# A change to a kernel

A Trainium2 kernel in raw Bass for eight cores. Each change is traced through the code before it is run; then its result is given, and at the end why.

## The inputs

The reference program's inputs, by name, type and shape, before any split over the cores:

~~~text
L0_attn_x: float32 [4, 1024, 128]
L0_attn_Wq: float32 [128, 128]
L0_attn_Wk: float32 [128, 128]
L0_attn_Wv: float32 [128, 128]
L0_attn_Wo: float32 [128, 128]
L0_attn_bo: float32 [128]
L0_attn_rel_emb: float32 [17]
L0_ffn_W_in: float32 [128, 128]
L0_ffn_b_in: float32 [128]
L0_ffn_W_gate: float32 [128, 8]
L0_ffn_b_gate: float32 [8]
L0_ffn_W1: float32 [8, 128, 512]
L0_ffn_b1: float32 [8, 512]
L0_ffn_W2: float32 [8, 512, 128]
L0_ffn_b2: float32 [8, 128]
L0_ffn_W_out: float32 [128, 128]
L0_ffn_b_out: float32 [128]
~~~

## The kernel

This version passes the check below. Parts that the changes do not touch are left out, as marked.

~~~python
from contextlib import ExitStack
from itertools import islice
import concourse.bass as bass
from concourse import mybir
F32 = mybir.dt.float32
BF16 = mybir.dt.bfloat16
I32 = mybir.dt.int32
ALU = mybir.AluOpType
ACT = mybir.ActivationFunctionType
AXX = mybir.AxisListType.X
P = 128
CORES = 8
BATCH = 4
SEQ = 1024
TILES = SEQ // P
QS = TILES // 2
CHUNK = 512
TPC = CHUNK // P
EXPERTS = 8
HID = 512
HT = HID // P
# ... lines 22 to 33 left out
NEWTON_STEPS = 3
MASKED = -1e30
LOWEST = -3e38
# ... lines 37 to 43 left out
K1, K1_ALL = columns(("ident", P), ("qlo", 1), ("klo", 1), ("klo0", 1), ("qbias", 1),
# ... lines 45 to 47 left out
K1_FIRST, P1_FIRST = K1["shift"].start, P1["w_out"].start
P2, P2_ALL = columns(("bo", P), ("rel", CLIP + 1), ("wv", P),
                     ("wq", GROUPS * P), ("wk", GROUPS * P), ("wo", GROUPS * P))
def consts(padded):
# ... lines 52 to 55 left out
    c[:, K1["ident"]] = np.eye(P)
    c[p, K1["shift"].start + 160 + p] = 1.0
    c[:, K1["neg"]] = np.where(p[None, :] > p[:, None], MASKED, 0.0)
    c[:, K1["qlo"]] = (1.0 * (r == 26) - ((r >= HD) & (r < 2 * HD)))[:, None]
    c[:, K1["qbias"]] = 1.0 * (r == 26)[:, None]
    klo = 1.0 * ((r == 24) | (r == 25)) - ((r >= 2 * HD) & (r < 3 * HD))
    c[:, K1["klo"]] = klo[:, None]
    c[:, K1["klo0"]] = (klo + (MASKED if padded else 0.0) * (r == 26))[:, None]
    c[:, K1["kbias"]] = 1.0 * ((r >= 24) & (r <= 26))[:, None]
    c[:, K1["pad"]] = 1.0 if padded else 0.0
    c[:, K1["order"]] = EXPERTS - np.arange(EXPERTS)
    c[p, K1["head"].start + p // 32] = 1.0
    return c
def build(nc, x, k1, p1, p2, w1, w2, out):
    ctx = ExitStack()
    with ctx:
        def sb(name, shape, dt=F32):
            return ctx.enter_context(nc.sbuf_tensor(name, shape, dt))
        def sem(name):
            return ctx.enter_context(nc.semaphore(name))
        PS = ctx.enter_context(nc.psum_tensor("PS", [P, 8, CHUNK], F32))
        bank = [PS[:, i, :] for i in range(8)]
        X = sb("X", [P, TILES, P])
        c1, par1, par2 = sb("c1", [P, K1_ALL]), sb("par1", [P, P1_ALL]), sb("par2", [P, P2_ALL])
        ident, shift, neg, order = (c1[:, K1[n]] for n in ("ident", "shift", "neg", "order"))
# ... lines 81 to 86 left out
        weights = sb("weights", [P, 4, W_PART], BF16)
        w1_hi, w1_lo = (weights[:, k, :].rearrange("p (e h) -> p e h", e=EXPERTS) for k in (0, 1))
        w2_hi, w2_lo = (weights[:, k, :].rearrange("p (e t d) -> p e t d", e=EXPERTS, t=HT) for k in (2, 3))
        stage_km = sb("stage_km", [P, 2 * W_PART])
# ... lines 91 to 93 left out
        ident_bf, neg_bf = sb("ident_bf", [P, P], BF16), sb("neg_bf", [P, P], BF16)
        b2o, b2_hi, b2_lo = sb("b2o", [PAIR, P]), sb("b2_hi", [PAIR, P], BF16), sb("b2_lo", [PAIR, P], BF16)
        bn, mv = sb("bn", [P, TILES, 6]), sb("mv", [P, TILES, 2])
        rstd, var_eps, newton = sb("rstd", [P, TILES]), sb("var_eps", [P, TILES]), sb("newton", [P, TILES])
        xn = sb("xn", [P, TILES, P])
        t_hi, t_lo = sb("t_hi", [P, SEQ], BF16), sb("t_lo", [P, SEQ], BF16)
        xnT, h32 = sb("xnT", [P, 2, CHUNK]), sb("h32", [P, 2, CHUNK])
        shared = sb("shared", [P, (EXPERTS + HT) * CHUNK])
# ... lines 102 to 110 left out
        mid32 = part_of_shared(2, HT, CHUNK)
        mid_hi, mid_lo = sb("mid_hi", [P, 2, HT, CHUNK], BF16), sb("mid_lo", [P, 2, HT, CHUNK], BF16)
        routeT = sb("routeT", [PAIR, CHUNK], BF16)
        route_pair = sb("route_pair", [P, TILES, PAIR], BF16)
        logits, oh1, oh2, rtmp, route = (sb(n, [P, TILES, EXPERTS]) for n in ("logits", "oh1", "oh2", "rtmp", "route"))
        top1, top2, rt1, rt2 = (sb(n, [P, TILES]) for n in ("top1", "top2", "rt1", "rt2"))
        wq_sc = sb("wq_sc", [P, 2, GROUPS * P])
        wa_hi, wa_lo = sb("wa_hi", [P, 3, GROUPS, P], BF16), sb("wa_lo", [P, 3, GROUPS, P], BF16)
        wv_hi, wv_lo = sb("wv_hi", [P, P], BF16), sb("wv_lo", [P, P], BF16)
        A, A0 = sb("A", [P, BAND]), sb("A0", [P, BAND])
        sq_far, rel_diff, keep = sb("sq_far", [P, 1]), sb("rel_diff", [P, CLIP]), sb("keep", [P, 1])
        msk, m2 = sb("msk", [P, P]), sb("m2", [P, P])
# ... lines 123 to 129 stand in the diff
        RING = 4
        shared_at[0] = 0
        T = part_of_shared(RING, 4, BAND)
        cs, turned = part_of_shared(2, CHUNK), part_of_shared(CHUNK)
        mxp = sb("mxp", [P, RING, 4, 3])
        M4 = sb("M4", [P, RING, P], BF16)
        nmax, nmr = sb("nmax", [P, RING, 4]), sb("nmr", [P, RING, 4])
        PT = sb("PT", [P, RING, 4, P])
        rec = sb("rec", [P, 4 * QS])
# ... lines 139 to 152 left out
        s_scale, s_scaled, s_ahi, s_aw = (sem("attention_" + n) for n in ("scale", "scaled", "hi", "weights_ready"))
        s_out = sem("stored")
        s_last_tile = [sem(f"last_tile{t}_full") for t in range(2)]
        s_last_added = [sem(f"last_tile{t}_added") for t in range(2)]
        s_guess, s_root = sem("root_guessed"), sem("root_ready")
        s_root_chain, s_root_step = sem("root_chain"), sem("root_step")
        def ffn_semaphores(n):
            return {s: sem(f"ffn{n}_{s}") for s in (
                "xn_ready", "tr_full", "xnT_ready", "h_full", "hi_ready", "h32_ready", "lo_ready", "lg_full",
                "lg_ready", "rt_d", "rt_e", "route_ready", "rT_full", "rT_ready", "b2_full", "b2_added",
                "up_full", "mid32_ready", "hi_act", "hi_dve", "lo_dve", "lo_pool", "dn_full", "added")}
# ... lines 164 to 170 stand in the diff
        b_free = [sem(f"attn_b_free{u}") for u in range(2)]
        block = ctx.enter_context(nc.Block())
        chain = [0]
        def gap(dve, ins):
            chain[0] += 1
            count = chain[0]
            ins.then_inc(s_vc, 1)
            yield
            dve.wait_ge(s_vc, count)
        def advance(steps, n):
            for _ in range(n):
                next(steps, None)
        def finish(steps):
            for _ in steps:
                pass
        reader = {3: None, 4: None, 5: None, 6: None, 7: None}
        def wait_bank(pe, b):
            if reader[b] is not None:
                pe.wait_ge(*reader[b])
        BLANKS = (26, 4, 2)
        BLANKS_BEHIND = {1: 5, 2: 4, 3: 4}
        def pe_blank(pe, times):
            blank = route_pair[:].rearrange("p t e -> p (t e)")
            for _ in range(times):
                pe.matmul(bank[3][:, 0:TILES * PAIR], blank[:, 0:P], blank, start=True, stop=True)
        def dve_layer_norm(dve, t0, tiles, xn_ready, root_by_pool=False, step=1):
            ts = slice(t0, t0 + step * (tiles - 1) + 1, step)
            for t in range(t0, t0 + step * tiles, step):
                ins = dve.bn_stats(bn[:, t, :], X[:, t, :])
            yield from gap(dve, ins)
            for t in range(t0, t0 + step * tiles, step):
                ins = dve.bn_aggr(mv[:, t, :], bn[:, t, :])
            yield from gap(dve, ins)
            yield from gap(dve, dve.tensor_scalar(var_eps[:, ts], mv[:, ts, 1], LN_EPS, None, ALU.add))
            guess = dve.tensor_scalar(rstd[:].bitcast(I32)[:, ts], var_eps[:].bitcast(I32)[:, ts], -0.5, ROOT_GUESS,
                                      ALU.mult, ALU.add)
            if root_by_pool:
                guess.then_inc(s_guess, 1)
                yield
# ... lines 210 to 221 stand in the diff
                yield
        def pool_root(pool, n, c):
            ts = tiles_of(n, c)
            pool.wait_ge(s_guess, 1)
            for step in range(NEWTON_STEPS):
                pool.tensor_tensor(newton[:, ts], rstd[:, ts], rstd[:, ts], ALU.mult).then_inc(s_root_chain, 1)
                pool.wait_ge(s_root_chain, 3 * step + 1)
                pool.tensor_tensor(newton[:, ts], newton[:, ts], var_eps[:, ts], ALU.mult).then_inc(s_root_chain, 1)
                pool.wait_ge(s_root_chain, 3 * step + 2)
                pool.tensor_scalar(newton[:, ts], newton[:, ts], -0.5, 1.5, ALU.mult, ALU.add).then_inc(s_root_chain, 1)
                pool.wait_ge(s_root_chain, 3 * step + 3)
                ins = pool.tensor_tensor(rstd[:, ts], rstd[:, ts], newton[:, ts], ALU.mult)
                ins.then_inc(s_root if step == NEWTON_STEPS - 1 else s_root_step, 1)
                if step < NEWTON_STEPS - 1:
                    pool.wait_ge(s_root_step, step + 1)
        def pe_transpose_tiles(pe, b, t0, tiles, xn_ready, seen, tr_full, step=1):
            wait_bank(pe, b)
            for k in range(tiles):
                pe.wait_ge(xn_ready, seen + k + 1)
                ins = pe.matmul(bank[b][:, P * k:P * (k + 1)], xn[:, t0 + step * k, :], ident, start=(k == 0), stop=True,
                                is_transpose=True, skip_group_check=True)
# ... lines 243 to 249 left out
        def act_w1_hi_of(act, e):
            act.wait_ge(s_st1_first if e == 0 else s_st1[0], 16)
            act.activation(weights[:, 0, expert(e)], stage[:, 0, expert(e)], ACT.Identity).then_inc(s_hi, 1)
        def act_w1_hi(act, k):
            act.wait_ge(s_st1[k], 16)
            act.activation(weights[:, 0, piece(k)], stage[:, 0, piece(k)], ACT.Identity).then_inc(s_hi, EPP)
# ... lines 256 to 265 left out
        def pe_fold(pe, e):
# ... lines 267 to 272 left out
            for ht in range(HT):
                ins = pe.matmul(bank[b][:, P * ht:P * (ht + 1)], w2_turned[:, e, ht, :], w_out, start=(ht == 0),
                                stop=True, skip_group_check=True)
            ins.then_inc(s_fold, 1)
            reader[b] = (s_lo2, e + 1)
        def act_fold(act, e):
            act.wait_ge(s_fold, e + 1)
            act.activation(w2_hi[:, e, :, :].rearrange("p t d -> p (t d)"), bank[fold_bank(e)], ACT.Identity,
                           scale=0.5).then_inc(s_hi2, 1)
        def dve_fold(dve, e):
            dve.wait_ge(s_hi2, e + 1)
            dve.scalar_tensor_tensor(out=w2_lo[:, e, :, :].rearrange("p t d -> p (t d)"), in0=bank[fold_bank(e)],
                                     scalar=0.5, in1=w2_hi[:, e, :, :].rearrange("p t d -> p (t d)"),
                                     op0=ALU.mult, op1=ALU.subtract).then_inc(s_lo2, 1)
        B2_BANK = 5
        def pe_fold_bias(pe):
# ... lines 289 to 291 left out
            reader[B2_BANK] = (s_b2sum, 1)
        def act_fold_bias(act):
            act.wait_ge(s_b2sum, 1)
            act.activation(b2_hi[:], b2o[:], ACT.Identity, scale=0.5).then_inc(s_b2hi, 1)
        def dve_fold_bias(dve):
            dve.wait_ge(s_b2full, 1)
            dve.tensor_tensor(b2o[:], bank[B2_BANK][0:PAIR, 0:P], b_out[0:PAIR, :], ALU.add).then_inc(s_b2sum, 1)
        def dve_fold_bias_lo(dve):
            dve.wait_ge(s_b2hi, 1)
            dve.scalar_tensor_tensor(out=b2_lo[:], in0=b2o[:], scalar=0.5, in1=b2_hi[:],
                                     op0=ALU.mult, op1=ALU.subtract).then_inc(s_b2, 1)
# ... lines 303 to 314 left out
        def normed(n, c):
            return sum(tiles for _, tiles in CHUNKS[n][:c + 1])
# ... lines 317 to 325 left out
        def buffer_columns(n, q):
            width = CHUNK // (MID_BUFFERS[n] // 2)
# ... lines 328 to 334 left out
        def wait_part(engine, n, kind, q, k):
            column = {"hi": 2, "lo": 3}[kind]
            who = PARTS[n][k][column]
            mine = [i for i, part in enumerate(PARTS[n]) if part[column] == who]
            engine.wait_ge(F[n][f"{kind}_{who}"], q * len(mine) + mine.index(k) + 1)
        def pe_ffn_transposes(pe, n, c):
# ... lines 341 to 343 left out
            reader[b] = (F[n]["xnT_ready"], c + 1)
        def pe_ffn_hidden(pe, n, c):
# ... lines 346 to 350 left out
            reader[b] = (F[n]["h32_ready"], c + 1)
        def pe_ffn_gate(pe, n, c):
# ... lines 353 to 355 left out
            for k in range(CHUNKS[n][c][1]):
                ins = pe.matmul(bank[b][:, EXPERTS * k:EXPERTS * (k + 1)], h32[:, c, P * k:P * (k + 1)],
                                w_gate, start=(k == 0), stop=True, skip_group_check=True)
            ins.then_inc(F[n]["lg_full"], 1)
            reader[b] = (F[n]["lg_ready"], c + 1)
        def ffn_pe(pe, n):
            f, CH = F[n], len(CHUNKS[n])
            def route_rows(c):
# ... lines 364 to 368 left out
                for k in range(tiles):
                    ins = pe.matmul(bank[7][0:PAIR, P * k:P * (k + 1)], route_pair[:, t0 + step_of(n, c) * k, :], ident_bf[:],
                                    start=(k == 0), stop=True, skip_group_check=True)
                ins.then_inc(f["rT_full"], 1)
                reader[7] = (f["rT_ready"], c + 1)
# ... lines 374 to 414 left out
            def last_down(c, e):
                q = c * EXPERTS + e
                hi, lo = mid_of(mid_hi, n, q, 0, HT), mid_of(mid_lo, n, q, 0, HT)
                for k in range(len(PARTS[n])):
                    wait_part(pe, n, "hi", q, k)
                    wait_part(pe, n, "lo", q, k)
                for t in range(CHUNKS[n][c][1]):
                    wait_bank(pe, 6 + t)
                    o, cols = bank[6 + t][:, P * t:P * (t + 1)], slice(P * t, P * (t + 1))
                    for ht in range(HT):
# ... lines 425 to 427 left out
                        ins = pe.matmul(o, m_l, w2_hi[:, e, ht, :], start=False, stop=(ht == HT - 1),
                                        skip_group_check=True)
                    ins.then_inc(s_last_tile[t], 1)
            def down(c, e):
# ... lines 432 to 435 left out
                hi, lo = mid_of(mid_hi, n, q, 0, HT), mid_of(mid_lo, n, q, 0, HT)
# ... lines 437 to 439 left out
                for k, (first, last, _, _) in enumerate(PARTS[n]):
                    wait_part(pe, n, "hi", q, k)
                    wait_part(pe, n, "lo", q, k)
                    for ht in range(first, last):
                        for t in range(CHUNKS[n][c][1]):
                            o, cols = bank[4 + s][:, P * t:P * (t + 1)], slice(P * t, P * (t + 1))
                            m_h, m_l = hi[:, ht, cols], lo[:, ht, cols]
                            pe.matmul(o, m_h, w2_hi[:, e, ht, :], start=(ht == 0 and t == 0), stop=False,
                                      skip_group_check=True)
                            pe.matmul(o, m_h, w2_lo[:, e, ht, :], start=False, stop=False, skip_group_check=True)
                            ins = pe.matmul(o, m_l, w2_hi[:, e, ht, :], start=False, stop=(ht == HT - 1),
                                            skip_group_check=True)
# ... lines 452 to 498 left out
        def act_ffn_transposed(act, n, c):
            act.wait_ge(F[n]["tr_full"], c + 1)
            act.activation(xnT[:, c, 0:width_of(n, c)], bank[INPUT_BANKS[n, c][0]][:, 0:width_of(n, c)],
                           ACT.Identity).then_inc(F[n]["xnT_ready"], 1)
        def act_ffn_hidden_hi(act, n, c):
            act.wait_ge(F[n]["h32_ready"], c + 1)
            act.activation(t_hi[:, tokens_of(n, c)], h32[:, c, 0:width_of(n, c)],
                           ACT.Identity).then_inc(F[n]["hi_ready"], 1)
# ... lines 507 to 510 left out
        def act_route_exp(act, n, c):
            ts = tiles_of(n, c)
            act.wait_ge(F[n]["rt_d"], c + 1)
            act.activation(rt2[:, ts], rt1[:, ts], ACT.Exp).then_inc(F[n]["rt_e"], 1)
        def ffn_act(act, n):
            f, CH = F[n], len(CHUNKS[n])
            def route_copy(c):
                act.wait_ge(f["rT_full"], c + 1)
                act.activation(routeT[:, 0:width_of(n, c)], bank[7][0:PAIR, 0:width_of(n, c)],
                               ACT.Identity).then_inc(f["rT_ready"], 1)
# ... lines 521 to 529 left out
            for c in range(CH):
                for e in range(EXPERTS):
# ... lines 532 to 536 left out
                    if (n, c, e) == (1, 0, 3):
                        act.wait_ge(s_k2, 16)
                        act.activation(neg_bf[:], neg, ACT.Identity).then_inc(s_bf, 1)
# ... lines 540 to 551 left out
                    for k, (first, last, hi_by, _) in enumerate(PARTS[n]):
# ... lines 553 to 561 left out
                        if n == 2 and hi_by == "act":
                            act.wait_ge(f["mid32_ready"], q * HT + last)
                            act.activation(mid_of(mid_hi, n, q, first, last), units_of(n, c, q, first, last),
                                           ACT.Identity).then_inc(f["hi_act"], 1)
# ... lines 566 to 587 left out
        def dve_ffn_hidden(dve, n, c):
            dve.wait_ge(F[n]["h_full"], c + 1)
            dve.tensor_scalar(h32[:, c, 0:width_of(n, c)], bank[INPUT_BANKS[n, c][1]][:, 0:width_of(n, c)], b_in, None,
                              ALU.add).then_inc(F[n]["h32_ready"], 1)
# ... lines 592 to 601 left out
        def dve_ffn_gate(dve, n, c):
            tiles = CHUNKS[n][c][1]
            dve.wait_ge(F[n]["lg_full"], c + 1)
            dve.tensor_tensor(logits[:, tiles_of(n, c), :],
                              bank[INPUT_BANKS[n, c][2]][:, 0:tiles * EXPERTS].rearrange("p (t e) -> p t e", t=tiles),
                              b_gate.unsqueeze(1).to_broadcast([P, tiles, EXPERTS]),
                              ALU.add).then_inc(F[n]["lg_ready"], 1)
# ... lines 609 to 616 left out
        def route_weights(dve, n, c):
            ts = tiles_of(n, c)
# ... lines 619 to 640 left out
        def ffn_dve(dve, n):
            f, CH = F[n], len(CHUNKS[n])
            def parts(c, e, between, n_between):
# ... lines 644 to 646 left out
                for k, (first, last, hi_by, lo_by) in enumerate(PARTS[n]):
                    hi, lo = mid_of(mid_hi, n, q, first, last), mid_of(mid_lo, n, q, first, last)
                    units = units_of(n, c, q, first, last)
                    if hi_by == "dve":
                        dve.wait_ge(f["mid32_ready"], q * HT + last)
                        dve.tensor_copy(hi, units).then_inc(f["hi_dve"], 1)
                        advance(between, n_between)
                    if lo_by == "dve":
                        wait_part(dve, n, "hi", q, k)
                        dve.tensor_tensor(lo, units, hi, ALU.subtract).then_inc(f["lo_dve"], 1)
                        advance(between, n_between)
            def add(c, e):
                q, (t0, tiles) = c * EXPERTS + e, CHUNKS[n][c]
                if (n, c, e) == (2, 1, EXPERTS - 1):
                    dve.wait_ge(f["added"], q)
                    for k in range(tiles):
                        t = t0 + step_of(n, c) * k
                        dve.wait_ge(s_last_tile[k], 1)
                        dve.scalar_tensor_tensor(out=X[:, t, :], in0=bank[6 + k][:, P * k:P * (k + 1)],
                                                 scalar=route[:, t, e:e + 1], in1=X[:, t, :],
                                                 op0=ALU.mult, op1=ALU.add).then_inc(s_last_added[k], 1)
# ... lines 668 to 671 left out
                for k in range(tiles):
                    t = t0 + step_of(n, c) * k
                    ins = dve.scalar_tensor_tensor(out=X[:, t, :], in0=bank[4 + e % 2][:, P * k:P * (k + 1)],
                                                   scalar=route[:, t, e:e + 1], in1=X[:, t, :],
                                                   op0=ALU.mult, op1=ALU.add)
                ins.then_inc(f["added"], 1)
            def add_bias(c, e):
# ... lines 679 to 682 left out
                dve.tensor_tensor(Xc, bank[6][:, 0:P * tiles].rearrange("p (t d) -> p t d", t=tiles), Xc,
                                  ALU.add).then_inc(f["b2_added"], 1)
# ... lines 685 to 697 left out
            for c in range(CH):
                for e in range(EXPERTS):
# ... lines 700 to 724 left out
                    else:
                        if (c, e) == (0, 2):
                            dve.wait_ge(a["x_added"], LAST_BLOCK + 1)
                            norm = dve_layer_norm(dve, *CHUNKS[2][1], F[2]["xn_ready"], root_by_pool=True, step=step_of(2, 1))
# ... lines 729 to 752 left out
                    if (n, c) == (1, 1):
                        if e == 4:
                            attn_dve_input(dve, 0)
                        if e >= 5:
                            attn_dve_project(dve, 2 * (e - 5))
                    behind = c * EXPERTS + e - DOWN_LAG[n]
                    if behind >= 0:
                        add(*divmod(behind, EXPERTS))
                    if e == ROUTE_AT[n, c] + 1:
                        add_bias(c, e)
                    if (n, c) == (1, 1) and e >= 5:
                        attn_dve_project(dve, 2 * (e - 5) + 1)
            for behind in range(CH * EXPERTS - DOWN_LAG[n], CH * EXPERTS):
                add(*divmod(behind, EXPERTS))
# ... lines 767 to 775 left out
        def dve_band(dve):
            dve.wait_ge(s_p2, 16)
            dve.wait_ge(s_k2, 16)
            yield from gap(dve, dve.tensor_scalar(rel_diff[:], rel[:, 0:CLIP], rel[:, CLIP:CLIP + 1], None,
                                                  ALU.subtract))
            yield from gap(dve, dve.memset(A[:], 0.0))
            for dist in range(CLIP):
                yield from gap(dve, dve.scalar_tensor_tensor(out=A[:, EDGE:], in0=shift[:, 144 + dist:144 + dist + P + CLIP],
                                                             scalar=rel_diff[:, dist:dist + 1], in1=A[:, EDGE:],
                                                             op0=ALU.mult, op1=ALU.add))
            yield from gap(dve, dve.tensor_scalar(A[:], A[:], rel[:, CLIP:CLIP + 1], None, ALU.add))
            dve.tensor_scalar(msk[:], neg, 0.0, None, ALU.is_lt)
            yield from gap(dve, dve.tensor_scalar(m2[:], A[:, P:], -1.0, 1.0, ALU.mult, ALU.add))
            yield from gap(dve, dve.tensor_tensor(m2[:], m2[:], msk[:], ALU.mult))
            yield from gap(dve, dve.tensor_tensor(A[:, P:], A[:, P:], m2[:], ALU.add))
            dve.tensor_copy(A0[:, P:], A[:, P:])
            yield from gap(dve, dve.tensor_scalar(keep[:], c1[:, K1["pad"]], -1.0, 1.0, ALU.mult, ALU.add))
            yield from gap(dve, dve.tensor_scalar(A0[:, 0:P], A[:, 0:P], keep[:], c1[:, K1["pad"]],
                                                  ALU.mult, ALU.add))
        def attention_weight(i):
            return (wq_sc[:, 0, :], wq_sc[:, 1, :], wk)[i]
        def wa_flat(w, i):
            return w[:, i, :, :].rearrange("p g c -> p (g c)")
        def act_attention_weights(act, step):
            if step == 0:
# ... lines 801 to 806 stand in the diff
                act.activation(wq_sc[:, 0, :], wq, ACT.Identity, scale=sq_far[:]).then_inc(s_scaled, 1)
            elif step == 1:
                act.wait_ge(s_scaled, 1)
                act.activation(wa_flat(wa_hi, 0), attention_weight(0), ACT.Identity)
                act.activation(wa_flat(wa_hi, 1), attention_weight(1), ACT.Identity)
            else:
                act.activation(wa_flat(wa_hi, 2), attention_weight(2), ACT.Identity)
                act.activation(wv_hi[:], wv, ACT.Identity).then_inc(s_ahi, 1)
# ... lines 815 to 822 left out
        PROJ = []
        LOWERED = GROUPS - 1
        for g in range(LOWERED):
            PROJ += [(KEY_ODD, g), (FAR, g), (NEAR, g)]
        EVEN = len(PROJ)
        PROJ += [(KEY_EVEN, g) for g in range(GROUPS)]
        LATE = EVEN + 2
        BEHIND = range(6, EVEN)
        KEYS = [i for i, (what, _) in enumerate(PROJ) if what in (KEY_EVEN, KEY_ODD)]
        PROJ_BANKS = (7, 6, 7, 6, 7, 6, 7, 4, 5, 7, 4, 6, 5)
        def proj_bank(i):
            return PROJ_BANKS[i]
        ATTN_INPUT_BANK = (7, 6)
        def attn_pe_input(pe, chunk):
            b = ATTN_INPUT_BANK[chunk]
            pe_transpose_tiles(pe, b, TPC * chunk, TPC, a["xn_ready"], TPC * chunk, a["tr_full"])
            reader[b] = (a["lo_ready"], chunk + 1)
        def attn_act_input(act, chunk):
            act.wait_ge(a["tr_full"], chunk + 1)
            act.activation(t_hi[:, CHUNK * chunk:CHUNK * (chunk + 1)], bank[ATTN_INPUT_BANK[chunk]],
                           ACT.Identity).then_inc(a["hi_ready"], 1)
        def attn_dve_input(dve, chunk):
            cols = slice(CHUNK * chunk, CHUNK * (chunk + 1))
# ... lines 846 to 848 left out
        def attn_pe_project(pe, i):
            what, g = PROJ[i]
            chunk = 1 if what == KEY_EVEN else 0
            cols = slice(CHUNK * chunk, CHUNK * (chunk + 1))
            w = {FAR: 0, NEAR: 1}.get(what, 2)
            b = proj_bank(i)
            if i in (0, EVEN):
                pe.wait_ge(a["hi_ready"], chunk + 1)
                pe.wait_ge(s_aw, 1)
            wait_bank(pe, b)
            pe.matmul(bank[b], wa_hi[:, w, g, :], t_hi[:, cols], start=True, stop=False)
            pe.matmul(bank[b], wa_lo[:, w, g, :], t_hi[:, cols], start=False, stop=False)
# ... lines 861 to 867 stand in the diff
            pe.matmul(bank[k], wa_hi[:, w, LOWERED, :], t_hi[:, 0:CHUNK], start=True, stop=False)
            pe.matmul(bank[k], wa_lo[:, w, LOWERED, :], t_hi[:, 0:CHUNK], start=False, stop=False)
            pe.matmul(bank[k], wa_hi[:, w, LOWERED, :], t_lo[:, 0:CHUNK], start=False,
                      stop=True).then_inc(a["ip_full"], 1)
        def attn_act_hi_in_place(act, k):
            act.wait_ge(a["ip_full"], k + 1)
            bias = c1[:, K1["kbias" if IN_PLACE[k][0] == KEY_ODD else "qbias"]]
            act.activation(ip_hi[:, k, :], bank[k], ACT.Identity, bias=bias).then_inc(a["ip_hi"], 1)
        def attn_pe_lower_in_place(pe, k):
            pe.wait_ge(a["ip_hi"], k + 1)
# ... lines 878 to 883 stand in the diff
            act.activation(dst, bank[k], ACT.Identity).then_inc(a["ip_done"], 1)
        def attn_act_project(act, i):
            act.wait_ge(a["pr_full"], i + 1)
            if i >= PBUF:
                act.wait_ge(a["pr_done"], i + 1 - PBUF)
            bias = c1[:, K1["qbias" if PROJ[i][0] in (FAR, NEAR) else "kbias"]]
            act.activation(pr_hi[:, i % PBUF, :], bank[proj_bank(i)], ACT.Identity, bias=bias).then_inc(a["pr_hi"], 1)
        def keys_full(i):
            what, g = PROJ[i]
            return Kfull[int(what == KEY_EVEN)][:, g, :]
        def attn_dve_project(dve, i):
            what, g = PROJ[i]
            dve.wait_ge(a["pr_hi"], i + 1)
            src, hi = bank[proj_bank(i)], pr_hi[:, i % PBUF, :]
            if what in (FAR, NEAR):
                dst = QF[:, g, :] if what == FAR else QB[:, g, :]
                dve.scalar_tensor_tensor(out=dst, in0=hi, scalar=c1[:, K1["qlo"]], in1=src,
                                         op0=ALU.mult, op1=ALU.add).then_inc(a["pr_done"], 1)
                return
            lo = 0
            if what == KEY_EVEN:
                lo = P
                dve.scalar_tensor_tensor(out=keys_full(i)[:, 0:P], in0=hi[:, 0:P], scalar=c1[:, K1["klo0"]],
                                         in1=src[:, 0:P], op0=ALU.mult, op1=ALU.add)
            dve.scalar_tensor_tensor(out=keys_full(i)[:, lo:], in0=hi[:, lo:], scalar=c1[:, K1["klo"]],
                                     in1=src[:, lo:], op0=ALU.mult, op1=ALU.add).then_inc(a["pr_done"], 1)
        def key_place(what, g, j):
            return KM[:, g, j, :].rearrange("p (s two k) -> p s two k", two=2, k=P)[:, :, int(what == KEY_ODD), :]
        def attn_pool_keys(pool, i, first=0, last=4):
# ... lines 913 to 919 stand in the diff
                                         head.unsqueeze(2).to_broadcast([P, QS, P]), ALU.mult)
            if last == 4:
                ins.then_inc(a["k_ready"], 1)
        def attn_pool_keys_in_place(pool):
            pool.wait_ge(a["ip_done"], 1)
            pool.wait_ge(a["k_first"], 1)
            for j in range(4):
                head = c1[:, K1["head"].start + j:K1["head"].start + j + 1]
                ins = pool.tensor_tensor(key_place(KEY_ODD, LOWERED, j),
                                         Kfull[0][:, LOWERED, :].rearrange("p (s k) -> p s k", k=P),
# ... lines 930 to 936 stand in the diff
                                     scale=head)
            if last == 4:
                ins.then_inc(ready, 1)
        def attn_dve_keys(dve, i):
            dve.wait_ge(s_lo, EXPERTS - 1)
            dve.wait_ge(s_lo2, EXPERTS)
            dve.wait_ge(a["pr_done"], i + 1)
            for j in range(4):
                head = c1[:, K1["head"].start + j:K1["head"].start + j + 1]
                ins = dve.tensor_scalar(key_place(*PROJ[i], j), keys_full(i).rearrange("p (s k) -> p s k", k=P),
                                        head, None, ALU.mult)
            ins.then_inc(a["k_first"], 1)
        def value_bank(r):
            return (3, 7)[r]
        def attn_pe_values(pe, r):
            wait_bank(pe, value_bank(r))
            for k in range(TPC):
                tok = slice(P * (TPC * r + k), P * (TPC * r + k + 1))
                o = bank[value_bank(r)][:, P * k:P * (k + 1)]
                pe.matmul(o, t_hi[:, tok], wv_hi[:], start=(k == 0), stop=False, skip_group_check=True)
                pe.matmul(o, t_hi[:, tok], wv_lo[:], start=False, stop=False, skip_group_check=True)
                ins = pe.matmul(o, t_lo[:, tok], wv_hi[:], start=False, stop=True, skip_group_check=True)
            ins.then_inc(a["v_full"], 1)
            reader[value_bank(r)] = (a["v_ready"], r + 1)
        def attn_act_values(act, r):
            act.wait_ge(a["v_full"], r + 1)
            if r == 0:
                act.wait_ge(s_one, 1)
            act.activation(vaug[:, TPC * r:TPC * (r + 1), :, 0:HD].rearrange("p t h d -> p (t h) d"),
                           bank[value_bank(r)].rearrange("p (th d) -> p th d", d=HD), ACT.Identity).then_inc(a["v_ready"], 1)
# ... lines 967 to 971 left out
        def far_steps(s):
            far = 2 * P * s
            if far + BAND <= CHUNK:
                return [(0, far, True)]
            return [(0, CHUNK, False), (CHUNK, far, True)]
        def far_pieces(s):
            return sum(k1_ > k0 for k0, k1_, _ in far_steps(s))
        HALVES = [(t, n, u) for t, (g, s) in enumerate(STAGES) for n in range(len(far_steps(s))) for u in range(2)]
        UNITS = [(t, kt) for t, (g, s) in enumerate(STAGES) for kt in range(2 * s + 2)]
        def lowered_by(t):
            return sum(s > 0 for _, s in STAGES[:t + 1])
        last_unit = [max(i for i, (t, _) in enumerate(UNITS) if t == st) for st in range(len(STAGES))]
# ... lines 984 to 988 left out
        def attention_events():
# ... lines 990 to 1017 left out
            late = None
# ... lines 1019 to 1021 left out
            while k <= len(HALVES) or ready or lowered is not None or lower is not None or small or late or norm or route:
# ... lines 1023 to 1027 left out
                if lowered is not None:
                    ready.extend(i for i, (st, _) in enumerate(UNITS) if st == lowered)
                    lowered = None
                began, read, reads_late = units_done, None, None
                if late is None and lower is None and small and (small[0][0] <= k or k > len(HALVES)):
                    _, step, g = small.pop(0)
                    reads_late = (step, g)
                while credit >= 1 and ready:
                    unit()
                    credit -= 1
                    if lower is not None and late is None:
                        read, lowered, lower = ("MA", lower), lower, None
                        ev.append(("MP", lowered))
                if lower is not None and late is None:
# ... lines 1042 to 1049 left out
                if late or read:
                    ev.append(late or read)
# ... lines 1052 to 1054 left out
                if late == ("FGD", 0):
# ... lines 1056 to 1061 left out
                if late == ("OD", LAST_BLOCK // 2):
                    norm = NORM_ROUNDS
                late = (reads[reads_late[0]], reads_late[1]) if reads_late else None
# ... lines 1065 to 1070 left out
        def block_bank(w):
            return 6 if w == LAST_BLOCK else 7
        def pe_event(pe, kind, i):
            if kind == "B":
                t, n, u = HALVES[i]
                g, s = STAGES[t]
                if i == 0:
                    pe.wait_ge(a["ip_done"], len(IN_PLACE))
# ... lines 1079 to 1085 stand in the diff
                if i >= 2:
                    pe.wait_ge(b_free[u], i // 2)
                k0, k1_, band = far_steps(s)[n]
                far = k1_ - k0
                qs = slice(P * s, P * (s + 1))
                for j in (2 * u, 2 * u + 1):
                    if band:
                        pe.matmul(bank[j][:, far + P:far + BAND], ident_bf[:], neg_bf[:],
                                  start=True, stop=False, skip_group_check=True)
                    if far:
                        ins = pe.matmul(bank[j][:, 0:far], QF[:, g, qs], KM[:, g, j, k0:k1_],
                                        start=not band, stop=True, skip_group_check=True)
                    if band:
                        ins = pe.matmul(bank[j][:, far:far + BAND], QB[:, g, qs], KM[:, g, j, k1_:k1_ + BAND],
                                        start=False, stop=True, skip_group_check=True)
                ins.then_inc(b_full[u], 1)
                for k in range(BLANKS_BEHIND.get(i, 0)):
                    if k == 0:
                        wait_bank(pe, 7)
                    pe.matmul(bank[7], ident_bf[:], t_hi[:, 0:CHUNK], start=True, stop=True)
            elif kind == "MP":
# ... lines 1107 to 1110 left out
                pe.wait_ge(a["m4_ready"], n)
                wait_bank(pe, 7)
                pe.matmul(bank[7][:, 0:P], ident_bf[:], QF[:, g, P * s:P * (s + 1)], start=True, stop=False,
                          skip_group_check=True)
                pe.matmul(bank[7][:, 0:P], M4[:, i % RING, :], ident_bf[:], start=False, stop=True,
                          skip_group_check=True).then_inc(a["mt_full"], 1)
                reader[7] = (a["mt_done"], n)
            elif kind == "S":
# ... lines 1119 to 1121 left out
                if kt == 0 and s:
                    pe.wait_ge(a["mt_done"], lowered_by(t))
                wait_bank(pe, 4 + i % 2)
                if kt == 2 * s:
                    pe.wait_ge(a["td_ready"], t + 1)
                for j in range(4):
                    o = slice(P * j, P * (j + 1))
                    if kt >= 2 * s:
                        ins = pe.matmul(bk[:, o], T[:, t % RING, j, P * (kt - 2 * s):P * (kt - 2 * s + 1)], ident,
                                        start=(j == 0), stop=True, is_transpose=True, skip_group_check=True)
                    else:
                        ins = pe.matmul(bk[:, o], KM[:, g, j, P * kt:P * (kt + 1)], QF[:, g, P * s:P * (s + 1)],
                                        start=(j == 0), stop=True, skip_group_check=True)
                ins.then_inc(a["s_full"], 1)
                reader[4 + i % 2] = (a["exp_done"], i + 1)
            elif kind == "PV":
# ... lines 1138 to 1140 left out
                if i == 0:
                    pe.wait_ge(a["v_ready"], 2)
# ... lines 1143 to 1146 left out
                for j in range(4):
                    ins = pe.matmul(bank[6][32 * j:32 * (j + 1), o], vaug[:, (1 - kt % 2) * QS + kt // 2, 4 * g + j, :],
                                    PT[:, i % RING, j, :], start=(kt == 0), stop=(kt == 2 * s + 1),
                                    skip_group_check=True)
                ins.then_inc(a["pv_done"], 1)
                reader[6] = (a["cs_ready"], t // QS + 1)
            elif kind == "O":
# ... lines 1154 to 1156 left out
                slots = sorted({s for _, _, s in block_steps(i)})
                for k, g, s in block_steps(i):
                    o = slice(P * slots.index(s), P * (slots.index(s) + 1))
                    ins = pe.matmul(bank[b][:, o], ctxn[:, P * k:P * (k + 1)], wo[:, g, :], start=(k == 0),
                                    stop=(k >= QS // 2), skip_group_check=True)
                ins.then_inc(a["o_full"], 1)
                reader[b] = (a["x_added"], i + 1)
# ... lines 1164 to 1169 left out
        def act_event(act, kind, i):
            if kind == "S":
                if i >= RING:
                    act.wait_ge(a["pv_done"], i + 1 - RING)
                act.wait_ge(a["s_full"], i + 1)
                act.activation(PT[:, i % RING, :, :], bank[4 + i % 2].rearrange("p (j q) -> p j q", j=4),
                               ACT.Exp).then_inc(a["exp_done"], 1)
            elif kind == "MA":
# ... lines 1178 to 1180 left out
                act.wait_ge(a["mt_full"], lowered_by(i))
                act.activation(QF[:, g, P * s:P * (s + 1)], bank[7][:, 0:P], ACT.Identity).then_inc(a["mt_done"], 1)
            elif kind == "CS":
# ... lines 1184 to 1186 left out
                act.activation(cs[:, i % 2, :], bank[6], ACT.Identity).then_inc(a["cs_ready"], 1)
# ... lines 1188 to 1193 left out
            elif kind == "M" and i in (1, 2):
                attn_act_keys(act, EVEN + 2, a["k_third"], 2 * i - 2, 2 * i)
        def pool_event(pool, kind, i):
            if kind == "M":
                r = i % RING
                m4v = M4[:, r, :].rearrange("p (j r) -> p j r", r=32)
                pool.wait_ge(a["nmax_ready"], i + 1)
                if i >= RING:
                    pool.wait_ge(a["s_full"], last_unit[i - RING] + 1)
                lowest = nmax
                if STAGES[i][1]:
                    n, lowest = lowered_by(i), nmr
                    pool.tensor_copy(m4v[:, :, 24], nmax[:, r, :]).then_inc(a["m_chain"], 1)
                    pool.wait_ge(a["m_chain"], n)
                    pool.tensor_tensor(m4v[:, :, 25], nmax[:, r, :], m4v[:, :, 24], ALU.subtract).then_inc(a["m4_ready"], 1)
                    pool.wait_ge(a["m4_ready"], n)
                    pool.tensor_tensor(nmr[:, r, :], m4v[:, :, 24], m4v[:, :, 25], ALU.add).then_inc(a["nm_ready"], 1)
                    pool.wait_ge(a["nm_ready"], n)
                pool.tensor_tensor(T[:, r, :, :], T[:, r, :, :],
                                   lowest[:, r, :].unsqueeze(2).to_broadcast([P, 4, BAND]),
                                   ALU.add).then_inc(a["td_ready"], 1)
                if i < 4:
                    attn_pool_keys(pool, KEYS[-1], i, i + 1)
                if i == 4:
                    pool.wait_ge(a["xn_ready"], TPC)
                    pool.tensor_tensor(X[:, 0:QS, :], X[:, 0:QS, :], bo.unsqueeze(1).to_broadcast([P, QS, P]),
                                       ALU.add).then_inc(a["x_biased"], 1)
        first_route = route_weights(nc.vector, 2, 0)
        first_norm = dve_layer_norm(nc.vector, *CHUNKS[2][0], F[2]["xn_ready"], step=step_of(2, 0))
        def normalise(dve, i):
            blocks = turned.rearrange("p (c r) -> p c r", r=32)
            dve.wait_ge(a["cs_ready"], i + 1)
            yield from gap(dve, dve.transpose(turned, cs[:, i % 2, :]))
            yield from gap(dve, dve.reciprocal(rec[:], blocks[:, :, HD]))
            yield from gap(dve, dve.tensor_tensor(blocks[:, :, 0:HD], blocks[:, :, 0:HD],
                                                  rec[:].unsqueeze(2).to_broadcast([P, 4 * QS, HD]), ALU.mult))
# ... lines 1230 to 1232 left out
        def dve_event(dve, kind, i):
            if kind == "R":
# ... lines 1235 to 1246 left out
                if t >= RING:
                    dve.wait_ge(a["s_full"], last_unit[t - RING] + 1)
# ... lines 1249 to 1251 left out
                for j in (2 * u, 2 * u + 1):
                    ins = dve.tensor_tensor_reduce(out=T[:, r, j, :], in0=bank[j][:, far:far + BAND], in1=a_[:],
                                                   scale=1.0, scalar=LOWEST, op0=ALU.mult, op1=ALU.max,
                                                   accum_out=mxp[:, r, j, 2:3])
                ins.then_inc(b_free[u], 1)
            elif kind == "M":
                g, s = STAGES[i]
                r = i % RING
                steps = sum(len(far_steps(STAGES[t][1])) for t in range(i + 1))
                for u in range(2):
# ... lines 1262 to 1270 stand in the diff
                dve.wait_ge(a["o_full"], i + 1)
                if i:
                    dve.wait_ge(a["x_added"], i)
                else:
                    dve.wait_ge(a["x_biased"], 1)
                slots = sorted({s for _, _, s in block_steps(i)})
                Xq = X[:, slots[0]:slots[-1] + 1:slots[-1] - slots[0], :]
                dve.tensor_tensor(Xq, bank[block_bank(i)][:, 0:P * len(slots)].rearrange("p (t d) -> p t d", d=P), Xq,
                                  ALU.add).then_inc(a["x_added"], 1)
# ... lines 1280 to 1293 left out
            elif kind == "FGD":
                dve_ffn_hidden_lo(dve, 2, 0)
                dve_ffn_gate(dve, 2, 0)
        def attention_pe(pe):
            attn_pe_values(pe, 0)
            for k in range(len(IN_PLACE)):
                attn_pe_lower_in_place(pe, k)
            attn_pe_input(pe, 1)
# ... lines 1302 to 1307 stand in the diff
            attn_act_in_place(act, 0)
            attn_act_in_place(act, 1)
            attn_act_input(act, 1)
            attn_act_in_place(act, 2)
            attn_act_project(act, EVEN)
            attn_act_project(act, EVEN + 1)
            attn_act_values(act, 0)
# ... lines 1315 to 1320 stand in the diff
        def attention_dve(dve):
            dve.wait_ge(F[1]["added"], 2 * EXPERTS)
            finish(dve_layer_norm(dve, TPC, TPC, a["xn_ready"]))
            for i in BEHIND:
                if i == BEHIND[-1]:
                    attn_dve_input(dve, 1)
                attn_dve_project(dve, i)
            for i in range(EVEN, LATE):
                attn_dve_project(dve, i)
                if i == EVEN:
# ... lines 1331 to 1340 left out
        def _(sp):
# ... lines 1342 to 1349 left out
            sp.dma_start(c1[:, 0:K1_FIRST], k1[:, 0:K1_FIRST]).then_inc(s_k1, 16)
# ... lines 1351 to 1362 left out
            sp.dma_start(c1[:, K1_FIRST:K1_ALL], k1[:, K1_FIRST:K1_ALL]).then_inc(s_k2, 16)
# ... lines 1364 to 1376 left out
        def _(pool):
# ... lines 1378 to 1386 left out
        def _(dve):
# ... lines 1388 to 1391 left out
        def _(act):
# ... lines 1393 to 1396 left out
        def _(pe):
# ... lines 1398 to 1400 left out
def kernel(**inputs):
    import numpy as np
    import concourse.bacc as bacc
    from concourse.bass_utils import run_bass_kernel_spmd
# ... lines 1405 to 1444 left out
~~~

## The check

Each version is built for the chip and then run in the instruction-level simulator with its race detector on. The run must end, and the outputs must be finite and agree with the reference within bounds. A version can fail by a data race, a semaphore race, a deadlock, NaN or inf, wrong values, a read of memory that it has not written, or a refusal by the build. The simulator fills memory that was never written with NaN and refuses most reads of bytes that still belong to an earlier tile. The race detector takes semaphore waits and drains, with what follows from them, as order. Queue order serves between TensorE's matmuls and transposes, except in the row-tile case below; on another engine it does not order a compute instruction's write after an earlier compute instruction's read, whatever the distance. It also counts as data races, when nothing orders them, two engines on one PSUM bank and 32-partition quadrant, reads included; two matmuls from different row tiles of one tiling mode into one bank and quadrant; and two Pool instructions in which different Q7 cores both read or both write the same 16 partitions, the cores being counted from each operand's start partition. A wait on an engine's compute instruction covers its earlier compute instructions. Most reads of SBUF or PSUM bytes last written under another tensor's name are refused, padding included.

## Change 1, to the kernel above

~~~diff
--- before.py
+++ after.py
@@ -123,7 +123,7 @@
         vaug = sb("vaug", [P, TILES, HEADS, 32])
         QF, QB = sb("QF", [P, GROUPS, CHUNK], BF16), sb("QB", [P, GROUPS, CHUNK], BF16)
         ip_hi = mid_lo[:, 0, 0:3, :]
-        low_rows = sb("low_rows", [P, 2, P], BF16)
+        low_rows = sb("low_rows", [P, 3, P], BF16)
         PBUF = 3
         pr_hi = sb("pr_hi", [P, PBUF, CHUNK], BF16)
         Kfull = [sb("Kfull", [P, GROUPS, CHUNK], BF16), mid_hi[:, 0, :, :]]
@@ -164,7 +164,7 @@
         F = {1: ffn_semaphores(1), 2: ffn_semaphores(2)}
         a = {s_: sem("attn_" + s_) for s_ in (
             "xn_ready", "tr_full", "hi_ready", "lo_ready", "x_biased", "pr_full", "pr_hi", "pr_done", "k_ready",
-            "k_first", "k_second", "k_third", "ip_full", "ip_hi", "ip_low", "ip_done", "v_full", "v_ready", "nmax_ready", "m_chain", "m4_ready", "nm_ready", "mt_full", "mt_done", "td_ready", "s_full",
+            "k_first", "k_second", "k_third", "ip_full", "ip_hi", "ip_low", "ip_done", "late_low", "late_done", "v_full", "v_ready", "nmax_ready", "m_chain", "m4_ready", "nm_ready", "mt_full", "mt_done", "td_ready", "s_full",
             "exp_done", "pv_done", "cs_ready", "ctxn_ready",
             "o_full", "x_added")}
         b_full = [sem(f"attn_b_full{u}") for u in range(2)]
@@ -210,12 +210,18 @@
                 dve.wait_ge(s_root, 1)
             else:
                 yield from gap(dve, guess)
-            for _ in range(0 if root_by_pool else NEWTON_STEPS):
-                yield from gap(dve, dve.scalar_tensor_tensor(out=newton[:, ts], in0=rstd[:, ts], scalar=-0.5, in1=rstd[:, ts],
-                                                   op0=ALU.mult, op1=ALU.mult))
-                yield from gap(dve, dve.tensor_tensor(newton[:, ts], newton[:, ts], var_eps[:, ts], ALU.mult))
-                yield from gap(dve, dve.scalar_tensor_tensor(out=rstd[:, ts], in0=newton[:, ts], scalar=1.5, in1=rstd[:, ts],
-                                                   op0=ALU.add, op1=ALU.mult))
+            if not root_by_pool:
+                y, x, h = rstd[:, ts], var_eps[:, ts], newton[:, ts]
+                yield from gap(dve, dve.tensor_tensor(h, y, y, ALU.mult))
+                yield from gap(dve, dve.tensor_tensor(h, h, x, ALU.mult))
+                yield from gap(dve, dve.scalar_tensor_tensor(out=h, in0=h, scalar=-10.0 / 3.0, in1=h,
+                                                             op0=ALU.add, op1=ALU.mult))
+                yield from gap(dve, dve.scalar_tensor_tensor(out=y, in0=h, scalar=5.0, in1=y, op0=ALU.add, op1=ALU.mult))
+                yield from gap(dve, dve.scalar_tensor_tensor(out=h, in0=y, scalar=-27.0 / 1024.0, in1=y,
+                                                             op0=ALU.mult, op1=ALU.mult))
+                yield from gap(dve, dve.tensor_tensor(h, h, x, ALU.mult))
+                yield from gap(dve, dve.scalar_tensor_tensor(out=y, in0=h, scalar=9.0 / 16.0, in1=y,
+                                                             op0=ALU.add, op1=ALU.mult))
             for t in range(t0, t0 + step * tiles, step):
                 dve.tensor_scalar(xn[:, t, :], X[:, t, :], mv[:, t, 0:1], rstd[:, t:t + 1],
                                   ALU.subtract, ALU.mult).then_inc(xn_ready, 1)
@@ -801,6 +807,7 @@
                 act.wait_ge(s_p2, 16)
                 act.activation(low_rows[:, 0, :], ident, ACT.Identity, scale=c1[:, K1["qlo"]])
                 act.activation(low_rows[:, 1, :], ident, ACT.Identity, scale=c1[:, K1["klo"]])
+                act.activation(low_rows[:, 2, :], ident, ACT.Identity, scale=c1[:, K1["klo0"]])
                 act.activation(sq_far[:], rel[:, CLIP:CLIP + 1], ACT.Identity, scale=SCALE).then_inc(s_scale, 1)
                 act.activation(wq_sc[:, 1, :], wq, ACT.Identity, scale=SCALE)
                 act.wait_ge(s_scale, 1)
@@ -861,7 +868,7 @@
             if i in (0, EVEN):
                 pe.wait_ge(a["lo_ready"], chunk + 1)
             pe.matmul(bank[b], wa_hi[:, w, g, :], t_lo[:, cols], start=False, stop=True).then_inc(a["pr_full"], 1)
-            reader[b] = (a["pr_done"], i + 1)
+            reader[b] = (a["pr_done"], i + 1) if i < LATE else (a["late_done"], i + 1 - LATE)
         IN_PLACE = ((KEY_ODD, 2), (FAR, 0), (NEAR, 1))
         def attn_pe_project_in_place(pe, k):
             w = IN_PLACE[k][1]
@@ -878,6 +885,15 @@
             rows = low_rows[:, int(IN_PLACE[k][0] == KEY_ODD), :]
             pe.matmul(bank[k], rows, ip_hi[:, k, :], start=False, stop=True,
                       skip_group_check=True).then_inc(a["ip_low"], 1)
+        def attn_pe_lower_late(pe, i):
+            pe.wait_ge(a["pr_hi"], i + 1)
+            b, hi = bank[proj_bank(i)], pr_hi[:, i % PBUF, :]
+            pe.matmul(b[:, 0:P], low_rows[:, 2, :], hi[:, 0:P], start=False, stop=True, skip_group_check=True)
+            pe.matmul(b[:, P:CHUNK], low_rows[:, 1, :], hi[:, P:CHUNK], start=False, stop=True,
+                      skip_group_check=True).then_inc(a["late_low"], 1)
+        def attn_act_late(act, i):
+            act.wait_ge(a["late_low"], i + 1 - LATE)
+            act.activation(keys_full(i), bank[proj_bank(i)], ACT.Identity).then_inc(a["late_done"], 1)
         def attn_act_in_place(act, k):
             act.wait_ge(a["ip_low"], k + 1)
             dst = (Kfull[0], QF, QB)[k][:, LOWERED, :]
@@ -913,7 +929,10 @@
             if i == KEYS[0]:
                 pool.wait_ge(s_lo, EXPERTS - 1)
                 pool.wait_ge(s_lo2, EXPERTS)
-            pool.wait_ge(a["pr_done"], i + 1)
+            if i < LATE:
+                pool.wait_ge(a["pr_done"], i + 1)
+            else:
+                pool.wait_ge(a["late_done"], i + 1 - LATE)
             for j in range(first, last):
                 head = c1[:, K1["head"].start + j:K1["head"].start + j + 1]
                 ins = pool.tensor_tensor(key_place(*PROJ[i], j), keys_full(i).rearrange("p (s k) -> p s k", k=P),
@@ -930,7 +949,10 @@
                                          head.unsqueeze(2).to_broadcast([P, QS, P]), ALU.mult)
             ins.then_inc(a["k_ready"], 1)
         def attn_act_keys(act, i, ready, first=0, last=4):
-            act.wait_ge(a["pr_done"], i + 1)
+            if i < LATE:
+                act.wait_ge(a["pr_done"], i + 1)
+            else:
+                act.wait_ge(a["late_done"], i + 1 - LATE)
             for j in range(first, last):
                 head = c1[:, K1["head"].start + j:K1["head"].start + j + 1]
                 ins = act.activation(key_place(*PROJ[i], j), keys_full(i).rearrange("p (s k) -> p s k", k=P), ACT.Identity,
@@ -1079,7 +1101,10 @@
                 if i == 1:
                     wait_bank(pe, value_bank(0))
                 if t % 2 == 0 and 2 * t < len(STAGES) and n == 0 and u == 0:
-                    pe.wait_ge(a["pr_done"], EVEN + g + 1)
+                    if EVEN + g < LATE:
+                        pe.wait_ge(a["pr_done"], EVEN + g + 1)
+                    else:
+                        pe.wait_ge(a["late_done"], EVEN + g + 1 - LATE)
                     pe.wait_ge(a["k_ready"], g + 1 if g < LOWERED else GROUPS + 1)
                     if g < LOWERED:
                         pe.wait_ge(a[("k_first", "k_second", "k_third")[g]], 1)
@@ -1262,9 +1287,6 @@
                     dve.wait_ge(b_free[u], steps)
                 dve.tensor_reduce(nmax[:, r, :], mxp[:, r, :, 2 - far_pieces(s):], AXX, ALU.max,
                                   negate=True).then_inc(a["nmax_ready"], 1)
-                if i == 0:
-                    for late in range(LATE, len(PROJ)):
-                        attn_dve_project(dve, late)
             elif kind == "ND":
                 finish(normalise(dve, i))
             elif kind == "OD":
@@ -1302,6 +1324,8 @@
             for i in range(EVEN, len(PROJ)):
                 attn_pe_project(pe, i)
             attn_pe_values(pe, 1)
+            for i in range(LATE, len(PROJ)):
+                attn_pe_lower_late(pe, i)
             for kind, i in EVENTS:
                 pe_event(pe, kind, i)
         def attention_act(act):
@@ -1315,6 +1339,8 @@
             attn_act_project(act, EVEN + 2)
             attn_act_project(act, EVEN + 3)
             attn_act_values(act, 1)
+            attn_act_late(act, LATE)
+            attn_act_late(act, LATE + 1)
             attn_act_keys(act, EVEN + 1, a["k_second"])
             for kind, i in EVENTS:
                 act_event(act, kind, i)
~~~

### Trace

1. The hunks in order.
 - `low_rows` grows from [P,2,P] to [P,3,P] bf16, 256 B more per partition.
 - Semaphores `late_low` and `late_done` are added.
 - Three Newton steps on DVE become seven ops on `newton`, `rstd`, `var_eps`.
 - ACT fills `low_rows[:, 2, :]` from `ident` scaled by `klo0`.
 - `reader[b]` for i >= LATE names `late_done`.
 - New `attn_pe_lower_late` and `attn_act_late`.
 - Pool keys, ACT keys and the PE "B" event wait on `late_done` for late keys.
 - The DVE late projections leave the "M" event.
 - PE and ACT call the new functions before their events.

2. Constants. `PROJ_BANKS` has 13 entries, and 3(G-1)+G=13 gives GROUPS=4, LOWERED=3. So EVEN=9, LATE=11, and the late items are i=11 (g=2, bank 6) and i=12 (g=3, bank 5). With PBUF=3 their `pr_hi` slots are 2 and 0.

3. Root arithmetic. Let u=y²x. After two ops h=u; then h=(u-10/3)u; then y1=(u²-10u/3+5)y, which is 8/3 times the third-order step y(15-10u+3u²)/8. Next h=-27/1024·y1²·x. With y1=(8/3)z this is -(27·64)/(1024·9)·z²x = -(3/16)z²x. The last op gives (9/16-3/16·z²x)(8/3)z = (1.5-0.5z²x)z, an exact Newton step. A guess error near 3.4% becomes about 2.5·e³=1e-4, then 1.5·(1e-4)², about 1.5e-8. The values hold.

4. Root ordering. Does any op read a result still in the pipe? Each of the seven is wrapped in `gap`, which increments `s_vc` and waits for its own count. The Trainium skill's VectorE page warns that the drain does not make same-engine read-after-write safe; these waits supply what it asks. The final gap precedes the `xn` writes. In-place operands have identical patterns.

5. Yield count. Nine yields become seven, so an interleaved norm ends two yields sooner. Could `xn` be overwritten before its previous reader? `attention_dve` uses `finish`, where the count is immaterial. For the interleaved ones the earlier transposes precede `xnT_ready`, hidden and gate, which DVE has already passed through `h_full` and `lg_full`. X is already read by `bn_stats` at the generator's start. Some advance calls stand in lines left out, but `next(steps, None)` tolerates exhaustion.

6. `low_rows[:, 2, :]`. The source `klo0` lies in K1 between `klo` and `qbias`, before `shift`, hence in the same first DMA as `qlo` and `klo`, which neighbouring lines already read. Does PE see it written? `attn_pe_lower_late` waits `pr_hi` >= 12, incremented by a later ACT instruction, which covers earlier ACT writes. The extra 256 B cannot be totalled because some sizes are left out; the growth is small.

7. Late lowering values. `low_rows` row blocks are diagonal, so out[m,n] gains klo0[m]·hi[m,n] in columns 0..127 and klo[m]·hi[m,n] in 128..511. That is what `attn_dve_project` did with `klo0` and `klo` for KEY_EVEN. The diagonal entries 0, ±1 are exact in bf16, and -1e30 is rounded to bf16, a format in which the destination `Kfull` is stored anyway. Other products are zeros times finite values, so no NaN arises there.

8. PSUM accumulation. i=11 opens bank 6 with start=True over all 512 columns, which sets the written bits; both lowering matmuls use start=False, so they add. Between them PE touches bank 5 (i=12) and bank 7 (`attn_pe_values(pe, 1)`), not bank 6. The in-place path has the same shape, with `skip_group_check=True`. Operands are bf16 [128,128] by [128,128] and [128,384], fp32 output within one bank.

9. Bank collisions. ACT reads bank 6 to make `pr_hi`; PE lowers only after `pr_hi` >= 12. ACT reads bank 6 again after `late_low` >= 1; at that time PE may be writing bank 5, a different bank. ACT's second read, of bank 5, waits `late_low` >= 2. PE's next use of bank 5 is the odd "S" unit, whose `wait_bank` waits `late_done` >= 2. Bank 6 is next used by PV, whose opening wait is partly left out; PV reads `PT`, written by ACT exps queued after both late copies, and the exp semaphore that tells PE the score bank is free is an ACT increment also covering them. The printed S wait on `late_done` >= 2 precedes PV unit data in any case.

10. `pr_hi` slots. ACT project 11 waits `pr_done` >= 9 (i=8, slot 2); 12 waits >= 10 (i=9, slot 0). DVE still makes 11 increments: items 0..8, then 9 and 10. No later projection overwrites slots 2 or 0 while PE reads them.

11. `Kfull[1]` is `mid_hi[:, 0, :, :]`, and groups 2 and 3 now come from ACT. Could FFN 1 readers still be at those bytes? PE reads them in `down`; `late_low` follows all of those on PE. DVE or Pool reads of `hi` for the low halves end in `lo_*`, on which PE waited before its downs. ACT is therefore ordered behind all of them. The name remains `mid_hi`.

12. Readers of the late keys. Pool item 12 waits `late_done` >= 2. ACT item 11 in events M 1 and 2 waits `late_done` >= 1 on its own write, which is a true completion wait. PE "B" with g=2 and 3 waits >= 1 and >= 2. g=0 and 1 remain at `pr_done` 10 and 11, which are reached. Each new semaphore has a single incrementing engine in queue order.

13. Deadlock. PE: project 9..12, values 1, lower 11, lower 12, events. ACT: project 9, 10, values 0, project 11, 12, values 1, late 11, late 12, keys 10, events. PE values 1 needs bank 7, `pr_done` >= 10 from DVE, which needs `pr_hi` >= 10, made early by ACT. ACT values 1 needs `v_full` 2, issued before the lowering. PE lowering needs `pr_hi` 12 and 13, made before ACT blocks on `late_low`. No cycle appears. Pool's item 12 no longer depends on DVE at M 0.

14. Removed DVE waits. DVE lost `pr_hi` >= 12 and >= 13. Do later T slots depend on them? DVE "R" works from PE's scores, and the first "B" waits `ip_done` 3, an ACT instruction after the FFN 1 ACT writes of `shared`. That keeps the overlay ordered. FFN 2's rewrites of `mid_hi` follow the key reads through `k_ready` and `k_third`, which also lie behind `late_done`.

15. Weighing. The riskiest new access is ACT's write of `mid_hi[:, 0, 2:4, :]` from banks 6 and 5, closed by `act.wait_ge(a["late_low"], i + 1 - LATE)`, with reuse closed by the new `reader` entry. What remains open is SBUF room and waits on `pr_done` in unprinted lines. The forecast is a pass.

Verdict before the run: it passes the check (chance of passing: 87 in 100).

### Result

The version passed the check. It also gave the right result on a Trainium2 chip.

## Why change 1 passed

A near version deadlocked:

~~~text
DeadlockException: Deadlock detected!
simulate(): machine quiescent with 6 timeline(s) still parked — deadlock:
  Core 0: PE is stuck at I-3965 (EventSemaphore, just before kernel.py:1115): attn_pr_done (Sem200) is 11 and must be >= 12. Everything found on this core that adds to it has run; DVE I-857 (TensorScalarPtr, kernel.py:924) is the last in program order.
  Core 0: ACT is stuck at I-1867 (Activation, kernel.py:1197): attn_s_full (Sem220) is 10 and must be >= 11. PE I-3978 (Matmult, kernel.py:1155) would add 1, but comes 12 instructions after I-3965, where PE is stuck; 69 more instructions would add to it.
[cut]
~~~

From that version to this one:

~~~diff
--- before.py
+++ after.py
@@ -1102,5 +1102,8 @@
                     wait_bank(pe, value_bank(0))
                 if t % 2 == 0 and 2 * t < len(STAGES) and n == 0 and u == 0:
-                    pe.wait_ge(a["pr_done"], EVEN + g + 1)
+                    if EVEN + g < LATE:
+                        pe.wait_ge(a["pr_done"], EVEN + g + 1)
+                    else:
+                        pe.wait_ge(a["late_done"], EVEN + g + 1 - LATE)
                     pe.wait_ge(a["k_ready"], g + 1 if g < LOWERED else GROUPS + 1)
                     if g < LOWERED:
~~~

The place most easily broken is a wait left behind when the last two key projections (items 11 and 12) stop incrementing `pr_done`. DVE now runs `attn_dve_project` for items 0 to 10 only, so that semaphore ends at 11. PE's "B" event waits once per group. With EVEN = 9, `EVEN + g + 1` is 10, 11, 12 and 13 for g = 0 to 3.

In this version the branch `if EVEN + g < LATE:` keeps g = 0 and 1 on `pr_done`. It sends g = 2 and 3 to `pe.wait_ge(a["late_done"], EVEN + g + 1 - LATE)`, that is 1 and 2. `attn_act_late(act, LATE)` and `attn_act_late(act, LATE + 1)` supply both before ACT's events.

The near version differs only in keeping the old wait. Its message fits g = 2: PE is stuck because "attn_pr_done (Sem200) is 11 and must be >= 12", and everything that adds to it has run. ACT is parked behind PE: `attn_s_full` is 10 and needs 11, and the PE matmul that would add 1 comes 12 instructions after the stuck wait.

The deciding rule comes from the code and the message: a wait cannot pass a count that the program's increments never reach. The near version on a chip: not run.

The trace in hindsight. Step 12 decided it: waits of 1 and 2 on `late_done` for g = 2 and 3, and `pr_done` 10 and 11 reached for g = 0 and 1. Step 10 gave the total of 11 that the message confirms.

Step 13 is false in "Pool's item 12 no longer depends on DVE at M 0": the Pool "M" event first waits `a["nmax_ready"]` for `i + 1`, which DVE's M 0 increments. No cycle follows.

Step 5's route through `h_full` and `lg_full` does not fit `first_norm`: the last readers of `xn` before it are the attention's own transposes. DVE is behind those through `pr_hi`, for which `attn_dve_project(dve, EVEN)` waits, since PE runs `attn_pe_input(pe, 1)` before that projection.

Step 9's last sentence holds for PV 0 through S unit 1, on bank 5, which PE issues before it. PV 0's own data come from S unit 0 on bank 4, whose `wait_bank` names `pr_done`; ACT's exps also give the order there, as that step says just before.

Step 3's 3.4% guess error rests on the left-out `ROOT_GUESS`. Step 9's PV wait and step 13's event order rest partly on left-out lines. Step 15 named another access as riskiest. The pass settles its two doubts, SBUF room and unprinted `pr_done` waits.

To carry over. When some items of a loop move to another engine and semaphore, recount the old semaphore's final total and check every wait computed from the item index, including those in a distant event handler, against it.
